# A change to a kernel

A Trainium2 kernel in Tile for eight cores. Each change is traced through the code before it is run; then its result is given, and at the end why.

## The inputs

From the reference program:

~~~python
kernel_name = 'mk_seq_preln_d1_jaxref_r8_f1b352'
~~~

The reference program's inputs, by name, type and shape, before any split over the cores:

~~~text
L0_attn_x: bfloat16 [8, 512, 128]
L0_attn_g: bfloat16 [1]
L0_attn_uv_w: bfloat16 [640, 128]
L0_attn_gamma: bfloat16 [2, 128]
L0_attn_beta: bfloat16 [2, 128]
L0_attn_w_rel: bfloat16 [255]
L0_attn_o_w: bfloat16 [128, 256]
L0_attn_res_scale: bfloat16 [128]
L0_ffn_gamma: bfloat16 [128]
L0_ffn_beta: bfloat16 [128]
L0_ffn_Wr: bfloat16 [128, 8]
L0_ffn_br: bfloat16 [8]
L0_ffn_W1: bfloat16 [8, 128, 512]
L0_ffn_b1: bfloat16 [8, 512]
L0_ffn_W2: bfloat16 [8, 512, 128]
L0_ffn_b2: bfloat16 [8, 128]
~~~

## The kernel

This version passes the check below.

~~~python
import contextlib
import numpy as np
import ml_dtypes
import concourse.bass as bass
import concourse.tile as tile
from concourse import mybir
from concourse.kernels.custom_comms.mesh import tile_mesh_allgather_device
BF = mybir.dt.bfloat16
F32 = mybir.dt.float32
U32 = mybir.dt.uint32
ACT = mybir.ActivationFunctionType
OP = mybir.AluOpType
AX = mybir.AxisListType
PS = bass.MemoryType.PSUM
ENG = mybir.EngineType
EPS = 1e-5
RMS_FLOOR = 1e-5
def input_shard_spec():
    return {"L0_attn_x": (("core_a", "core_b", "hbm"), None, None)}
def _rope_tables():
    half = 64
    f = (10000.0 ** (np.arange(half) / half)).astype(np.float32)
    col = np.arange(512)
    pos = (col // 256) * 256 + 2 * (col % 128) + (col % 256) // 128
    ang = (pos[None, :].astype(np.float32) * f[:, None]).astype(np.float32).astype(np.float64)
    c, s = np.cos(ang), np.sin(ang)
    t = np.concatenate([np.concatenate([c, c], 0), np.concatenate([-s, s], 0)], 1)
    return t.astype(ml_dtypes.bfloat16)
def kernel(tc: tile.TileContext, ins: dict, outs: list) -> None:
    nc = tc.nc
    out = outs[0]
    x_d = ins["L0_attn_x"]
    rope_d = nc.inline_tensor(_rope_tables(), name="rope_tab")
    with contextlib.ExitStack() as st:
        cst = st.enter_context(tc.tile_pool(name="cst", bufs=1))
        wrk = st.enter_context(tc.tile_pool(name="wrk", bufs=2))
        hbuf = st.enter_context(tc.tile_pool(name="hbuf", bufs=6))
        ps = st.enter_context(tc.tile_pool(name="ps", bufs=4, space=PS))
        psy = st.enter_context(tc.tile_pool(name="psy", bufs=2, space=PS))
        psm = st.enter_context(tc.tile_pool(name="psm", bufs=2, space=PS))
        dram = st.enter_context(tc.tile_pool(name="dram", bufs=1, space=bass.MemoryType.DRAM))
        st.enter_context(tc.manual_schedule())
        ones = cst.tile([128, 128], BF, name="ones")
        nc.vector.memset(ones[:], 1.0)
        junk = cst.tile([128, 512], BF, name="junk")
        nc.vector.memset(junk[:], 0.0)
        vecs = cst.tile([128, 128], BF, name="vecs")
        nc.vector.memset(vecs[:], 0.0)
        mhalf = cst.tile([128, 4], F32, name="mhalf")
        nc.vector.memset(mhalf[:], -0.5)
        iot = cst.tile([128, 8], F32, name="iot")
        for i in range(8):
            nc.vector.memset(iot[:, i:i + 1], float(i))
        ident = cst.tile([128, 128], BF, name="ident")
        nc.gpsimd.affine_select(out=ident[:], in_=ones[:], pattern=[[-1, 128]], compare_op=OP.is_equal, fill=0.0, base=0, channel_multiplier=1)
        anti = cst.tile([128, 128], BF, name="anti")
        nc.gpsimd.affine_select(out=anti[:], in_=ones[:], pattern=[[1, 128]], compare_op=OP.is_equal, fill=0.0, base=-127, channel_multiplier=1)
        warm_ps = psy.tile([128, 512], F32, name="warm_ps", tag="y")
        def warm(n, cols=512):
            for _ in range(n):
                nc.tensor.matmul(warm_ps[:, 0:cols], lhsT=junk[:, 0:128], rhs=junk[:, 0:cols], start=True, stop=True)
        def row(ap):
            return ap.rearrange("(o d) -> o d", o=1)
        xt = cst.tile([128, 4, 128], BF, name="xt")
        nc.sync.dma_start(out=xt[:].rearrange("p (h t) d -> p h (t d)", h=2), in_=x_d[0].rearrange("(h p t) d -> p h (t d)", h=2, t=2))
        uvn = cst.tile([128, 5, 128], BF, name="uvn")
        nc.scalar.dma_start(out=uvn[:], in_=ins["L0_attn_uv_w"].rearrange("(p t) d -> p t d", t=5))
        nc.scalar.preload_act_table_set("silu_and_others")
        g_b = cst.tile([128, 1], BF, name="g_b")
        nc.scalar.dma_start(out=g_b[:], in_=row(ins["L0_attn_g"][:]).to_broadcast([128, 1]))
        rope = cst.tile([128, 2, 512], BF, name="rope")
        nc.scalar.dma_start(out=rope[:], in_=rope_d[:, :].rearrange("p (a l) -> p a l", a=2))
        gb = cst.tile([4, 128], BF, name="gb")
        nc.sync.dma_start(out=gb[0:2, :], in_=ins["L0_attn_gamma"][:, :])
        nc.sync.dma_start(out=gb[2:4, :], in_=ins["L0_attn_beta"][:, :])
        wpad = dram.tile([512], BF, name="wpad")
        wr_d = ins["L0_attn_w_rel"]
        nc.sync.dma_start(out=wpad[0:255], in_=wr_d[:])
        nc.sync.dma_start(out=wpad[255:512].rearrange("(p o) -> p o", o=1), in_=wr_d[254:255].rearrange("(p o) -> p o", o=1).to_broadcast([257, 1]))
        rs_b = cst.tile([128, 128], BF, name="rs_b")
        nc.sync.dma_start(out=rs_b[:], in_=row(ins["L0_attn_res_scale"][:]).to_broadcast([128, 128]))
        w1 = [cst.tile([128, 2, 512], BF, name=f"w1_{i}") for i in range(4)]
        w2 = [cst.tile([128, 8, 128], BF, name=f"w2_{i}") for i in range(4)]
        def load_w1(i):
            nc.sync.dma_start(out=w1[i][:], in_=ins["L0_ffn_W1"][2 * i:2 * i + 2].rearrange("e h f -> h e f"))
        def load_w2(i):
            nc.sync.dma_start(out=w2[i][:].rearrange("p (e c) h -> p e (c h)", e=2), in_=ins["L0_ffn_W2"][2 * i:2 * i + 2].rearrange("e (p c) h -> p e (c h)", c=4))
        own = cst.tile([128, 256], BF, name="own")
        nc.sync.dma_start(out=own[:], in_=ins["L0_attn_o_w"][:, :])
        hank = cst.tile([128, 258], BF, name="hank")
        nc.sync.dma_start(out=hank[:], in_=bass.AP(tensor=wpad[:].tensor, offset=wpad[:].offset, ap=[[2, 128], [1, 258]]))
        load_w1(0)
        b1b = cst.tile([128, 8, 4], BF, name="b1b")
        nc.sync.dma_start(out=b1b[:], in_=ins["L0_ffn_b1"].rearrange("e (p c) -> p e c", c=4))
        nc.sync.dma_start(out=vecs[36:37, :], in_=row(ins["L0_ffn_gamma"][:]))
        nc.sync.dma_start(out=vecs[37:38, :], in_=row(ins["L0_ffn_beta"][:]))
        nc.sync.dma_start(out=vecs[64:72, :], in_=ins["L0_ffn_b2"][:, :])
        wr = cst.tile([128, 8], BF, name="wr")
        nc.sync.dma_start(out=wr[:], in_=ins["L0_ffn_Wr"][:, :])
        br_b = cst.tile([128, 8], BF, name="br_b")
        nc.sync.dma_start(out=br_b[:], in_=row(ins["L0_ffn_br"][:]).to_broadcast([128, 8]))
        load_w2(0)
        for i in range(1, 4):
            load_w1(i)
            load_w2(i)
        st1 = cst.tile([128, 4, 6], F32, name="st1")
        mv1 = cst.tile([128, 4, 2], F32, name="mv1")
        vf = cst.tile([128, 2, 2], F32, name="vf")
        ve = cst.tile([128, 4], F32, name="ve")
        r2 = cst.tile([128, 4], F32, name="r2")
        rs1 = cst.tile([128, 4], F32, name="rs1")
        nb1 = cst.tile([128, 4], F32, name="nb1")
        xn = cst.tile([128, 4, 128], BF, name="xn")
        xnT = cst.tile([128, 512], BF, name="xnT")
        wt = cst.tile([128, 640], BF, name="wt")
        wsw = cst.tile([128, 128], BF, name="wsw")
        g_f = cst.tile([128, 1], F32, name="g_f")
        vg = cst.tile([128, 8], F32, name="vg")
        def bns(t):
            nc.vector.bn_stats(out=st1[:, t, :], in_=xt[:, t, :])
        def bna(t):
            nc.vector.bn_aggr(out=mv1[:, t, :], in_=st1[:, t, :])
        def rms_in(h):
            var = mv1[:, 2 * h:2 * h + 2, 1]
            nc.vector.tensor_scalar(out=vf[:, h, :], in0=var, scalar1=EPS * RMS_FLOOR * RMS_FLOOR, scalar2=None, op0=OP.max)
            nc.gpsimd.tensor_tensor(out=r2[:, 2 * h:2 * h + 2], in0=vf[:, h, :], in1=mhalf[:, 0:2], op=OP.pow)
        warm(6)
        wtp = ps.tile([128, 5, 128], BF, name="wtp", tag="mm")
        for t in range(5):
            nc.tensor.transpose(wtp[:, t, :], uvn[:, t, :], ident[:])
        vgp = psm.tile([128, 8], F32, name="vgp", tag="ms")
        nc.tensor.matmul(vgp[:, 0:4], lhsT=gb[:], rhs=ident[0:4, 0:4], start=True, stop=True)
        nc.tensor.matmul(vgp[0:64, 4:8], lhsT=gb[:, 64:128], rhs=ident[0:4, 0:4], start=True, stop=True)
        nc.tensor.matmul(vgp[64:128, 4:8], lhsT=gb[:, 0:64], rhs=ident[0:4, 0:4], start=True, stop=True)
        bns(0)
        bns(1)
        bns(2)
        bna(0)
        bna(1)
        rms_in(0)
        bns(3)
        nc.vector.tensor_copy(g_f[:], g_b[:])
        bna(2)
        bna(3)
        rms_in(1)
        nc.vector.tensor_copy(vg[:], vgp[:])
        wtv = wt[:].rearrange("d (p t) -> d t p", t=5)
        nc.scalar.activation(wtv[:, :, 102:128], wtp[:, :, 102:128], ACT.Copy, scale=g_f[:, 0:1])
        nc.scalar.activation(wtv[:, :, 0:102], wtp[:, :, 0:102], ACT.Copy, scale=g_f[:, 0:1])
        nc.gpsimd.tensor_copy(wsw[:, 0:64], wt[:, 576:640])
        nc.gpsimd.tensor_copy(wsw[:, 64:128], wt[:, 512:576])
        warm(3, 256)
        for h in range(2):
            xnp = ps.tile([128, 256], BF, name="xnp", tag="mm")
            for m in range(2):
                t = 2 * h + m
                nc.vector.tensor_scalar(out=xn[:, t, :], in0=xt[:, t, :], scalar1=mv1[:, t, 0:1], scalar2=r2[:, t:t + 1], op0=OP.subtract, op1=OP.mult)
                nc.tensor.transpose(xnp[:, m * 128:(m + 1) * 128], xn[:, t, :], ident[:])
            warm(1, 256)
            if h == 0:
                nc.scalar.copy(xnT[:, 0:256], xnp[:])
            else:
                nc.vector.tensor_copy(xnT[:, 256:512], xnp[:])
        nc.vector.tensor_scalar(out=ve[:], in0=mv1[:, :, 1], scalar1=EPS, scalar2=None, op0=OP.add)
        sa = cst.tile([128, 2, 512], BF, name="sa")
        for n in range(2):
            p = ps.tile([128, 512], F32, name="pj", tag="mm")
            w_ = wt[:, 512:640] if n == 0 else wsw[:]
            for h in range(2):
                nc.tensor.matmul(p[:, 256 * h:256 * h + 256], lhsT=w_, rhs=xnT[:, 256 * h:256 * h + 256], start=True, stop=True)
            nc.scalar.activation(sa[:, n, :], p[:], ACT.Silu)
        y1 = cst.tile([128, 4, 128], F32, name="y1")
        pre = cst.tile([128, 4, 128], F32, name="pre")
        def residual(h, part):
            hs = slice(2 * h, 2 * h + 2)
            if part == 0:
                for t in (2 * h, 2 * h + 1):
                    nc.gpsimd.tensor_scalar(out=y1[:, t, :], in0=xt[:, t, :], scalar1=rs1[:, t:t + 1], scalar2=nb1[:, t:t + 1], op0=OP.mult, op1=OP.add)
            else:
                nc.gpsimd.tensor_tensor(out=y1[:, hs], in0=y1[:, hs], in1=rs_b[:].unsqueeze(1).to_broadcast([128, 2, 128]), op=OP.mult)
                nc.gpsimd.tensor_tensor(out=pre[:, hs], in0=y1[:, hs], in1=xt[:, hs], op=OP.add)
        kr = cst.tile([128, 512], BF, name="kr")
        rt = cst.tile([128, 2, 2, 512], BF, name="rt")
        def rope_aff(eng, z, n, lo=0, hi=512):
            eng.tensor_scalar(out=rt[:, z, n, lo:hi], in0=sa[:, n, lo:hi], scalar1=vg[:, 4 * n + z:4 * n + z + 1], scalar2=vg[:, 4 * n + 2 + z:4 * n + 3 + z], op0=OP.mult, op1=OP.add)
        def rope_mul(eng, z, n, lo=0, hi=512):
            o = rt[:, z, n, lo:hi]
            eng.tensor_tensor(out=o, in0=o, in1=rope[:, n, lo:hi], op=OP.mult)
        w254 = cst.tile([128, 1], F32, name="w254")
        hd = cst.tile([128, 258], BF, name="hd")
        rope_aff(nc.gpsimd, 0, 0, 0, 256)
        rope_aff(nc.gpsimd, 0, 1, 0, 256)
        rope_mul(nc.gpsimd, 0, 0, 0, 256)
        rope_aff(nc.vector, 1, 0)
        rope_aff(nc.vector, 1, 1)
        rope_mul(nc.vector, 1, 0)
        rope_mul(nc.vector, 1, 1)
        rope_mul(nc.vector, 0, 1, 0, 256)
        nc.vector.tensor_tensor(out=kr[:], in0=rt[:, 1, 0, :], in1=rt[:, 1, 1, :], op=OP.add)
        rope_aff(nc.vector, 0, 0, 256, 512)
        rope_aff(nc.vector, 0, 1, 256, 512)
        rope_mul(nc.vector, 0, 0, 256, 512)
        rope_mul(nc.vector, 0, 1, 256, 512)
        nc.gpsimd.tensor_copy(w254[:], hank[:, 257:258])
        nc.gpsimd.tensor_tensor(out=rs1[:], in0=ve[:], in1=mhalf[:], op=OP.pow)
        nc.vector.tensor_scalar(out=hd[:], in0=hank[:], scalar1=w254[:, 0:1], scalar2=None, op0=OP.subtract)
        nc.vector.scalar_tensor_tensor(out=nb1[:], in0=mv1[:, :, 0], scalar=-1.0, in1=rs1[:], op0=OP.mult, op1=OP.mult)
        rb1 = cst.tile([128, 32], BF, name="rb1")
        b1f = cst.tile([128, 8, 4], F32, name="b1f")
        residual(0, 0)
        residual(0, 1)
        nc.gpsimd.tensor_copy(b1f[:], b1b[:])
        nc.gpsimd.tensor_scalar(out=rb1[:], in0=b1f[:].rearrange("p e c -> p (e c)"), scalar1=1.0, scalar2=0.0, op0=OP.mult, op1=OP.max)
        residual(1, 0)
        residual(1, 1)
        v = cst.tile([128, 4, 256], BF, name="v")
        u = cst.tile([128, 2, 2, 256], BF, name="u")
        for k in range(2):
            p = ps.tile([128, 2, 256], F32, name="pv", tag="mm")
            for m in range(2):
                t = 2 * k + m
                nc.tensor.matmul(p[:, m, :], lhsT=xnT[:, t * 128:(t + 1) * 128], rhs=wt[:, 256:512], start=True, stop=True)
            nc.scalar.activation(v[:, 2 * k:2 * k + 2, :], p[:], ACT.Silu)
        def uproj(h):
            p = ps.tile([128, 2, 256], F32, name="pu", tag="mm")
            for k in range(2):
                nc.tensor.matmul(p[:, k, :], lhsT=wt[:, 128 * k:128 * k + 128], rhs=xnT[:, 256 * h:256 * h + 256], start=True, stop=True)
            nc.scalar.activation(u[:, h], p[:], ACT.Silu)
        uproj(0)
        owp = psm.tile([128, 2, 128], BF, name="owp", tag="ms")
        for k in range(2):
            nc.tensor.transpose(owp[:, k, :], own[:, 128 * k:128 * k + 128], ident[:])
        owT = cst.tile([128, 2, 128], BF, name="owT")
        nc.scalar.copy(owT[:], owp[:])
        every = cst.tile([128, 2, 8, 256], BF, name="every")
        mine = cst.tile([128, 2, 2, 128], BF, name="mine")
        vt = cst.tile([128, 72], F32, name="vt")
        def qk(hf, jp, ker):
            qs = rt[:, 0, :, 256 * hf:256 * hf + 256]
            p = ps.tile([128, 2, 256], F32, name="qk", tag="mm")
            for m in range(2):
                js = slice((2 * jp + m) * 128, (2 * jp + m) * 128 + 128)
                corr = [(ti, 1 - ti + m) for ti in range(2)] if hf == 1 and jp == 0 else []
                nc.tensor.matmul(p[:, m, :], lhsT=kr[:, js], rhs=qs[:, 0, :], start=True, stop=False, skip_group_check=True)
                nc.tensor.matmul(p[:, m, :], lhsT=kr[:, js], rhs=qs[:, 1, :], start=False, stop=not corr, skip_group_check=True)
                for n, (ti, c0) in enumerate(corr):
                    nc.tensor.matmul(p[:, m, ti * 128:ti * 128 + 128], lhsT=hd[:, c0:c0 + 255:2], rhs=anti[:], start=False, stop=n == 1, skip_group_check=True)
            r = wrk.tile([128, 2, 256], BF, name="r")
            nc.scalar.activation(r[:], p[:], ACT.Relu, bias=w254[:, 0:1])
            return r
        def square(r, ker, jp, act=False):
            if act:
                nc.scalar.activation(ker[:, 2 * jp:2 * jp + 2, :], r[:], ACT.Square)
                return
            nc.vector.tensor_tensor(out=ker[:, 2 * jp:2 * jp + 2, :], in0=r[:], in1=r[:], op=OP.mult)
        def av_tile():
            return [ps.tile([128, 256], F32, name="av", tag="mm") for _ in range(2)]
        def av_mm(av, ker, jp, first):
            for ec in range(2):
                for jt in (2 * jp, 2 * jp + 1):
                    nc.tensor.matmul(av[ec][:], lhsT=v[:, jt, ec * 128:(ec + 1) * 128], rhs=ker[:, jt, :], start=first and jt == 2 * jp, stop=(not first) and jt == 2 * jp + 1)
        def gate(hf, av):
            zz = wrk.tile([128, 2, 256], BF, name="zz")
            for ec in range(2):
                gate_part(hf, av, zz, ec)
            return zz
        def gate_part(hf, av, zz, ec):
                nc.vector.scalar_tensor_tensor(out=zz[:, ec], in0=av[ec][:], scalar=1.0 / 128.0, in1=u[:, hf, ec], op0=OP.mult, op1=OP.mult)
        def o_mm(zz):
            o = ps.tile([128, 2, 128], F32, name="o", tag="mm")
            for m in range(2):
                for ec in range(2):
                    nc.tensor.matmul(o[:, m, :], lhsT=zz[:, ec, m * 128:(m + 1) * 128], rhs=owT[:, ec, :], start=ec == 0, stop=ec == 1)
            return o
        def ln2_stats(hf, o):
            x1 = wrk.tile([128, 2, 128], F32, name="x1")
            st2 = wrk.tile([128, 2, 6], F32, name="st2")
            mv2 = wrk.tile([128, 2, 2], F32, name="mv2")
            vin = wrk.tile([128, 2, 2], F32, name="vin")
            rr = wrk.tile([128, 2, 2], F32, name="rr")
            nc.vector.tensor_tensor(out=x1[:], in0=o[:], in1=pre[:, 2 * hf:2 * hf + 2, :], op=OP.add)
            for m in range(2):
                nc.vector.bn_stats(out=st2[:, m, :], in_=x1[:, m, :])
            for m in range(2):
                nc.vector.bn_aggr(out=mv2[:, m, :], in_=st2[:, m, :])
            nc.vector.tensor_scalar(out=vin[:, 1, :], in0=mv2[:, :, 1], scalar1=1.0 + EPS, scalar2=EPS * EPS, op0=OP.mult, op1=OP.add)
            lo = wrk.tile([128, 2, 2], F32, name="lo")
            nc.scalar.activation(lo[:, 1, :], vin[:, 1, :], ACT.Ln)
            nc.scalar.activation(rr[:, 1, :], lo[:, 1, :], ACT.Exp, scale=-0.5)
            nc.vector.tensor_scalar(out=vin[:, 0, :], in0=mv2[:, :, 1], scalar1=EPS, scalar2=None, op0=OP.add)
            nc.gpsimd.tensor_tensor(out=rr[:, 0, :], in0=vin[:, 0, :], in1=mhalf[:, 0:2], op=OP.pow)
            return x1, mv2, rr
        def ln2_norm(x1, mv2, rr):
            z2 = wrk.tile([128, 2, 128], BF, name="z2")
            for m in range(2):
                nc.vector.tensor_scalar(out=z2[:, m, :], in0=x1[:, m, :], scalar1=mv2[:, m, 0:1], scalar2=rr[:, 1, m:m + 1], op0=OP.subtract, op1=OP.mult)
            return z2
        x2 = cst.tile([128, 512], BF, name="x2")
        def ln2_tr(hf, z2):
            zp = psm.tile([128, 256], BF, name="zp", tag="ms")
            for m in range(2):
                nc.tensor.transpose(zp[:, m * 128:(m + 1) * 128], z2[:, m, :], ident[:])
            xs = x2[:, 256 * hf:256 * hf + 256]
            nc.vector.tensor_scalar(out=xs, in0=zp[:], scalar1=vt[:, 36:37], scalar2=vt[:, 37:38], op0=OP.mult, op1=OP.add)
            return xs
        def out_base(x1, mv2, rr):
            nb = wrk.tile([128, 2, 2], F32, name="nb")
            base = wrk.tile([128, 2, 128], F32, name="base")
            nc.gpsimd.tensor_tensor(out=nb[:, 0, :], in0=mv2[:, :, 0], in1=rr[:, 0, :], op=OP.mult)
            nc.gpsimd.tensor_scalar(out=nb[:, 0, :], in0=nb[:, 0, :], scalar1=-1.0, scalar2=0.0, op0=OP.mult, op1=OP.add)
            nc.gpsimd.tensor_scalar(out=nb[:, 1, :], in0=rr[:, 0, :], scalar1=1.0, scalar2=1.0, op0=OP.add, op1=OP.mult)
            for m in range(2):
                nc.gpsimd.tensor_scalar(out=base[:, m, :], in0=x1[:, m, :], scalar1=nb[:, 1, m:m + 1], scalar2=nb[:, 0, m:m + 1], op0=OP.mult, op1=OP.add)
            return base
        def router_mm(x2T):
            lg = psm.tile([128, 2, 8], F32, name="lg", tag="ms")
            for m in range(2):
                nc.tensor.matmul(lg[:, m, :], lhsT=x2T[:, m * 128:(m + 1) * 128], rhs=wr[:], start=True, stop=True)
            return lg
        def router_a(lg):
            ls = wrk.tile([128, 2, 8], F32, name="ls")
            nc.vector.tensor_tensor(out=ls[:], in0=lg[:], in1=br_b[:].unsqueeze(1).to_broadcast([128, 2, 8]), op=OP.add)
            t8 = wrk.tile([128, 2, 8], F32, name="t8")
            for m in range(2):
                nc.vector.max(out=t8[:, m, :], in_=ls[:, m, :])
            sh = wrk.tile([128, 2, 8], F32, name="sh")
            nc.vector.tensor_tensor(out=sh[:], in0=ls[:], in1=t8[:, :, 0:1].to_broadcast([128, 2, 8]), op=OP.subtract)
            return ls, t8, sh
        def router_e(ls, t8, sh):
            ex = wrk.tile([128, 2, 8], F32, name="ex")
            nc.scalar.activation(ex[:], sh[:], ACT.Exp)
            return ls, t8, ex
        def router_b(ls, t8, ex):
            i8 = wrk.tile([128, 2, 8], U32, name="i8")
            for m in range(2):
                nc.vector.max_index(out=i8[:, m, :], in_max=t8[:, m, :], in_values=ls[:, m, :])
            sm = wrk.tile([128, 2], F32, name="sm")
            nc.vector.tensor_reduce(out=sm[:], in_=ex[:], axis=AX.X, op=OP.add)
            eq = wrk.tile([128, 2, 2, 8], F32, name="eq")
            nc.vector.tensor_tensor(out=eq[:], in0=i8[:, :, 0:2].unsqueeze(3).to_broadcast([128, 2, 2, 8]), in1=iot[:].unsqueeze(1).unsqueeze(1).to_broadcast([128, 2, 2, 8]), op=OP.is_equal)
            rc = wrk.tile([128, 2], F32, name="rc")
            nc.vector.reciprocal(rc[:], sm[:])
            se = wrk.tile([128, 2, 8], F32, name="se")
            nc.vector.tensor_tensor(out=se[:], in0=eq[:, :, 0, :], in1=eq[:, :, 1, :], op=OP.add)
            pr = wrk.tile([128, 2, 8], F32, name="pr")
            nc.vector.tensor_tensor(out=pr[:], in0=ex[:], in1=rc[:].unsqueeze(2).to_broadcast([128, 2, 8]), op=OP.mult)
            s = wrk.tile([128, 2, 8], F32, name="s")
            nc.vector.tensor_tensor(out=s[:], in0=se[:], in1=pr[:], op=OP.mult)
            sb = wrk.tile([128, 2, 8], BF, name="sb")
            nc.gpsimd.tensor_copy(sb[:], s[:])
            return s, sb
        ke = cst.tile([8, 128], BF, name="ke")
        def vec_tr():
            vtp = psm.tile([128, 128], BF, name="vtp", tag="ms")
            nc.tensor.transpose(vtp[:], vecs[:], ident[:])
            return vtp
        c0 = cst.tile([128, 8], F32, name="c0")
        ct = cst.tile([128, 8], F32, name="ct")
        ctot = cst.tile([128, 1], F32, name="ctot")
        kt = cst.tile([128, 8], BF, name="kt")
        def c0_tile():
            return psm.tile([128, 8], F32, name="c0p", tag="ms")
        def consts_mm(c0p, es):
            for e in es:
                for c in range(4):
                    nc.tensor.matmul(c0p[:, e:e + 1], lhsT=w2[e // 2][:, (e % 2) * 4 + c, :], rhs=rb1[:, e * 4 + c:e * 4 + c + 1], start=(c == 0), stop=(c == 3))
        def consts_a(c0p):
            nc.scalar.copy(c0[:], c0p[:])
            nc.gpsimd.tensor_tensor(out=ct[:], in0=c0[:], in1=vt[:, 64:72], op=OP.add)
        def consts_b():
            cs = cst.tile([128, 8], F32, name="cs")
            nc.scalar.activation(cs[:], ct[:], ACT.Copy, accum_out=ctot[:])
            nc.gpsimd.tensor_scalar(out=kt[:], in0=c0[:], scalar1=ctot[:, 0:1], scalar2=-1.0, op0=OP.subtract, op1=OP.mult)
        def consts_c():
            kp = psm.tile([8, 128], BF, name="kp", tag="ms")
            nc.tensor.transpose(kp[:], kt[:], ident[:])
            nc.scalar.copy(ke[:], kp[:])
        hw = st.enter_context(tc.tile_pool(name="hw", bufs=3))
        class Group:
            def __init__(self, half, e, dve):
                self.half, self.e, self.dve = half, e, dve
                self.wide = half == 2
                self.lo = 256 if half == 1 else 0
                self.n = 512 if self.wide else 256
                self.tiles = list(range(self.lo // 128, (self.lo + self.n) // 128))
                self.hT = self.hp = self.y = None
            def up(self, c2):
                if c2 == 0:
                    self.hT = (hw if self.wide else hbuf).tile([128, 4, self.n], BF, name="hTw" if self.wide else "hT")
                e, n = self.e, self.n
                if self.wide:
                    dst = [ps.tile([128, 512], F32, name="hpw", tag="mm")[:] for _ in range(2)]
                else:
                    hp = ps.tile([128, 2, 256], F32, name="hp", tag="mm")
                    dst = [hp[:, 0, :], hp[:, 1, :]]
                for m in range(2):
                    c = 2 * c2 + m
                    nc.tensor.matmul(dst[m], lhsT=w1[e // 2][:, e % 2, c::4], rhs=x2[:, self.lo:self.lo + n], start=True, stop=True)
                for m in range(2):
                    c = 2 * c2 + m
                    b = b1f[:, e, c:c + 1]
                    if c in self.dve:
                        nc.vector.tensor_scalar(out=self.hT[:, c, :], in0=dst[m], scalar1=b, scalar2=0.0, op0=OP.add, op1=OP.max)
                    else:
                        nc.scalar.activation(self.hT[:, c, :], dst[m], ACT.Relu, bias=b)
            def down(self, i2):
                y = psy.tile([128, 2, 128], F32, name="y", tag="y")
                e = self.e
                for m in range(2):
                    i = 2 * i2 + m
                    for c in range(4):
                        nc.tensor.matmul(y[:, m, :], lhsT=self.hT[:, c, i * 128:(i + 1) * 128], rhs=w2[e // 2][:, (e % 2) * 4 + c, :], start=c == 0, stop=c == 3)
                for m in range(2):
                    t = self.tiles[2 * i2 + m]
                    left[t] -= 1
                    if left[t] == 0:
                        dst = mine[:, t // 2, t % 2, :]
                    else:
                        na = wrk.tile([128, 128], F32, name=f"acc{t}")
                        dst = na[:]
                    nc.vector.scalar_tensor_tensor(out=dst, in0=y[:, m, :], scalar=S[t // 2][:, t % 2, e:e + 1], in1=acc[t], op0=OP.mult, op1=OP.add)
                    acc[t] = dst
        def s_tr(sb):
            sp = psm.tile([8, 2, 128], BF, name="sp", tag="ms")
            for m in range(2):
                nc.tensor.transpose(sp[:, m, :], sb[:, m, :], ident[:])
            sT = wrk.tile([8, 2, 128], BF, name="sT")
            nc.vector.tensor_copy(sT[:], sp[:])
            return sT
        def const_term(hf, sT):
            cp = psm.tile([128, 2, 128], F32, name="cp", tag="ms")
            na = wrk.tile([128, 2, 128], F32, name="accc")
            for m in range(2):
                nc.tensor.matmul(cp[:, m, :], lhsT=sT[:, m, :], rhs=ke[:], start=True, stop=True)
            for m in range(2):
                t = 2 * hf + m
                nc.vector.tensor_tensor(out=na[:, m, :], in0=cp[:, m, :], in1=acc[t], op=OP.add)
                acc[t] = na[:, m, :]
        def gather(hf):
            tile_mesh_allgather_device(
                tc, every[:, hf], mine[:, hf].rearrange("p t d -> p (t d)"),
                "R p f -> S p R f", replica_groups=[list(range(8))])
            od = out.rearrange("r (h p t) d -> h p r (t d)", h=2, t=2)
            for q in range(2):
                nc.sync.dma_start(out=od[hf][:, 4 * q:4 * q + 4, :], in_=every[:, hf, 4 * q:4 * q + 4, :])
        kerA = wrk.tile([128, 4, 256], BF, name="ker")
        kerB = wrk.tile([128, 4, 256], BF, name="ker")
        rA0 = qk(0, 0, kerA)
        rA1 = qk(0, 1, kerA)
        square(rA0, kerA, 0)
        uproj(1)
        rB1 = qk(1, 1, kerB)
        nc.scalar.preload_act_table_set("natural_log_exp_and_others")
        square(rB1, kerB, 1, act=True)
        vtp = vec_tr()
        square(rA1, kerA, 1)
        nc.vector.tensor_copy(vt[:], vtp[:, 0:72])
        avA = av_tile()
        av_mm(avA, kerA, 0, True)
        av_mm(avA, kerA, 1, False)
        rB0 = qk(1, 0, kerB)
        zA = wrk.tile([128, 2, 256], BF, name="zz")
        gate_part(0, avA, zA, 0)
        gate_part(0, avA, zA, 1)
        oA = o_mm(zA)
        lA = ln2_stats(0, oA)
        square(rB0, kerB, 0)
        avB = av_tile()
        av_mm(avB, kerB, 1, True)
        c0p = c0_tile()
        consts_mm(c0p, range(4))
        av_mm(avB, kerB, 0, False)
        z2A = ln2_norm(*lA)
        ln2_tr(0, z2A)
        consts_mm(c0p, range(4, 8))
        consts_a(c0p)
        zB = wrk.tile([128, 2, 256], BF, name="zz")
        gate_part(1, avB, zB, 0)
        gate_part(1, avB, zB, 1)
        bA = out_base(*lA)
        S = [None, None]
        acc = [bA[:, 0, :], bA[:, 1, :], None, None]
        left = [8, 8, 8, 8]
        G = [Group(0, e, ()) for e in range(2)] + [Group(0, 2, (1,))] + [Group(2, e, (1,)) for e in range(3, 8)] + [Group(1, e, (1,)) for e in range(3)]
        G[0].up(0)
        G[0].up(1)
        lgA = router_mm(x2[:, 0:256])
        oB = o_mm(zB)
        RA = router_a(lgA)
        RA = router_e(*RA)
        G[1].up(0)
        lB = ln2_stats(1, oB)
        G[1].up(1)
        S[0], sbA = router_b(*RA)
        z2B = ln2_norm(*lB)
        consts_b()
        warm(3, 256)
        G[2].up(0)
        warm(3, 256)
        G[2].up(1)
        bB = out_base(*lB)
        acc[2], acc[3] = bB[:, 0, :], bB[:, 1, :]
        ln2_tr(1, z2B)
        consts_c()
        G[0].down(0)
        lgB = router_mm(x2[:, 256:512])
        RB = router_a(lgB)
        G[3].up(0)
        G[1].down(0)
        G[3].up(1)
        RB = router_e(*RB)
        sTA = s_tr(sbA)
        G[2].down(0)
        def interleave(up, down, hook=None):
            for k in range(2):
                if up is not None:
                    up.up(k)
                if down.wide:
                    down.down(k)
                elif k == 1:
                    down.down(0)
                if hook is not None and k == 0:
                    hook()
        box = {}
        def hook2():
            S[1], box["sbB"] = router_b(*RB)
        def hook3():
            const_term(0, sTA)
        def hook4():
            box["sTB"] = s_tr(box["sbB"])
        def hook5():
            const_term(1, box["sTB"])
        hook2()
        hooks = {3: hook3, 4: hook4, 5: hook5}
        for n in range(3, len(G)):
            interleave(G[n + 1] if n + 1 < len(G) else None, G[n], hooks.get(n))
            if n == 7:
                gather(0)
        gather(1)
~~~

## The check

Each version is built for the chip and then run in the instruction-level simulator with its race detector on. The run must end, and the outputs must be finite and agree with the reference within bounds. A version can fail by a data race, a semaphore race, a deadlock, NaN or inf, wrong values, a read of memory that it has not written, or a refusal by the build. The simulator fills memory that was never written with NaN and refuses most reads of bytes that still belong to an earlier tile. Tile gives a tile its slot at its first write; tiles of one tag take their slots in the order in which the code first writes them, while other ready work may be reordered; a deadlock over slots is found when the kernel is built.

## Change 1, to the kernel above

~~~diff
--- before.py
+++ after.py
@@ -272,29 +272,34 @@
                 for ec in range(2):
                     nc.tensor.matmul(o[:, m, :], lhsT=zz[:, ec, m * 128:(m + 1) * 128], rhs=owT[:, ec, :], start=ec == 0, stop=ec == 1)
             return o
-        def ln2_stats(hf, o):
-            x1 = wrk.tile([128, 2, 128], F32, name="x1")
-            st2 = wrk.tile([128, 2, 6], F32, name="st2")
-            mv2 = wrk.tile([128, 2, 2], F32, name="mv2")
-            vin = wrk.tile([128, 2, 2], F32, name="vin")
-            rr = wrk.tile([128, 2, 2], F32, name="rr")
-            nc.vector.tensor_tensor(out=x1[:], in0=o[:], in1=pre[:, 2 * hf:2 * hf + 2, :], op=OP.add)
-            for m in range(2):
-                nc.vector.bn_stats(out=st2[:, m, :], in_=x1[:, m, :])
-            for m in range(2):
-                nc.vector.bn_aggr(out=mv2[:, m, :], in_=st2[:, m, :])
-            nc.vector.tensor_scalar(out=vin[:, 1, :], in0=mv2[:, :, 1], scalar1=1.0 + EPS, scalar2=EPS * EPS, op0=OP.mult, op1=OP.add)
-            lo = wrk.tile([128, 2, 2], F32, name="lo")
-            nc.scalar.activation(lo[:, 1, :], vin[:, 1, :], ACT.Ln)
-            nc.scalar.activation(rr[:, 1, :], lo[:, 1, :], ACT.Exp, scale=-0.5)
-            nc.vector.tensor_scalar(out=vin[:, 0, :], in0=mv2[:, :, 1], scalar1=EPS, scalar2=None, op0=OP.add)
-            nc.gpsimd.tensor_tensor(out=rr[:, 0, :], in0=vin[:, 0, :], in1=mhalf[:, 0:2], op=OP.pow)
-            return x1, mv2, rr
-        def ln2_norm(x1, mv2, rr):
-            z2 = wrk.tile([128, 2, 128], BF, name="z2")
-            for m in range(2):
-                nc.vector.tensor_scalar(out=z2[:, m, :], in0=x1[:, m, :], scalar1=mv2[:, m, 0:1], scalar2=rr[:, 1, m:m + 1], op0=OP.subtract, op1=OP.mult)
-            return z2
+        class LN2:
+            def __init__(self, hf, o):
+                self.hf, self.o = hf, o
+                self.x1 = wrk.tile([128, 2, 128], F32, name="x1")
+                self.st2 = wrk.tile([128, 2, 6], F32, name="st2")
+                self.mv2 = wrk.tile([128, 2, 2], F32, name="mv2")
+                self.vin = wrk.tile([128, 2, 2], F32, name="vin")
+                self.rr = wrk.tile([128, 2, 2], F32, name="rr")
+                self.lo = wrk.tile([128, 2], F32, name="lo")
+                self.z2 = wrk.tile([128, 2, 128], BF, name="z2")
+            def res(self, m):
+                nc.vector.tensor_tensor(out=self.x1[:, m, :], in0=self.o[:, m, :], in1=pre[:, 2 * self.hf + m, :], op=OP.add)
+            def stats(self):
+                for m in range(2):
+                    nc.vector.bn_stats(out=self.st2[:, m, :], in_=self.x1[:, m, :])
+                for m in range(2):
+                    nc.vector.bn_aggr(out=self.mv2[:, m, :], in_=self.st2[:, m, :])
+                var = self.mv2[:, :, 1]
+                nc.vector.tensor_scalar(out=self.vin[:, 1, :], in0=var, scalar1=1.0 + EPS, scalar2=EPS * EPS, op0=OP.mult, op1=OP.add)
+                nc.vector.tensor_scalar(out=self.vin[:, 0, :], in0=var, scalar1=EPS, scalar2=None, op0=OP.add)
+            def rstd(self):
+                nc.scalar.activation(self.lo[:], self.vin[:, 1, :], ACT.Ln)
+                nc.scalar.activation(self.rr[:, 1, :], self.lo[:], ACT.Exp, scale=-0.5)
+            def rstd_outer(self):
+                nc.gpsimd.tensor_tensor(out=self.rr[:, 0, :], in0=self.vin[:, 0, :], in1=mhalf[:, 0:2], op=OP.pow)
+            def norm(self):
+                for m in range(2):
+                    nc.vector.tensor_scalar(out=self.z2[:, m, :], in0=self.x1[:, m, :], scalar1=self.mv2[:, m, 0:1], scalar2=self.rr[:, 1, m:m + 1], op0=OP.subtract, op1=OP.mult)
         x2 = cst.tile([128, 512], BF, name="x2")
         def ln2_tr(hf, z2):
             zp = psm.tile([128, 256], BF, name="zp", tag="ms")
@@ -303,7 +308,8 @@
             xs = x2[:, 256 * hf:256 * hf + 256]
             nc.vector.tensor_scalar(out=xs, in0=zp[:], scalar1=vt[:, 36:37], scalar2=vt[:, 37:38], op0=OP.mult, op1=OP.add)
             return xs
-        def out_base(x1, mv2, rr):
+        def out_base(ln):
+            x1, mv2, rr = ln.x1, ln.mv2, ln.rr
             nb = wrk.tile([128, 2, 2], F32, name="nb")
             base = wrk.tile([128, 2, 128], F32, name="base")
             nc.gpsimd.tensor_tensor(out=nb[:, 0, :], in0=mv2[:, :, 0], in1=rr[:, 0, :], op=OP.mult)
@@ -317,38 +323,38 @@
             for m in range(2):
                 nc.tensor.matmul(lg[:, m, :], lhsT=x2T[:, m * 128:(m + 1) * 128], rhs=wr[:], start=True, stop=True)
             return lg
-        def router_a(lg):
-            ls = wrk.tile([128, 2, 8], F32, name="ls")
-            nc.vector.tensor_tensor(out=ls[:], in0=lg[:], in1=br_b[:].unsqueeze(1).to_broadcast([128, 2, 8]), op=OP.add)
-            t8 = wrk.tile([128, 2, 8], F32, name="t8")
-            for m in range(2):
-                nc.vector.max(out=t8[:, m, :], in_=ls[:, m, :])
-            sh = wrk.tile([128, 2, 8], F32, name="sh")
-            nc.vector.tensor_tensor(out=sh[:], in0=ls[:], in1=t8[:, :, 0:1].to_broadcast([128, 2, 8]), op=OP.subtract)
-            return ls, t8, sh
-        def router_e(ls, t8, sh):
-            ex = wrk.tile([128, 2, 8], F32, name="ex")
-            nc.scalar.activation(ex[:], sh[:], ACT.Exp)
-            return ls, t8, ex
-        def router_b(ls, t8, ex):
-            i8 = wrk.tile([128, 2, 8], U32, name="i8")
-            for m in range(2):
-                nc.vector.max_index(out=i8[:, m, :], in_max=t8[:, m, :], in_values=ls[:, m, :])
-            sm = wrk.tile([128, 2], F32, name="sm")
-            nc.vector.tensor_reduce(out=sm[:], in_=ex[:], axis=AX.X, op=OP.add)
-            eq = wrk.tile([128, 2, 2, 8], F32, name="eq")
-            nc.vector.tensor_tensor(out=eq[:], in0=i8[:, :, 0:2].unsqueeze(3).to_broadcast([128, 2, 2, 8]), in1=iot[:].unsqueeze(1).unsqueeze(1).to_broadcast([128, 2, 2, 8]), op=OP.is_equal)
-            rc = wrk.tile([128, 2], F32, name="rc")
-            nc.vector.reciprocal(rc[:], sm[:])
-            se = wrk.tile([128, 2, 8], F32, name="se")
-            nc.vector.tensor_tensor(out=se[:], in0=eq[:, :, 0, :], in1=eq[:, :, 1, :], op=OP.add)
-            pr = wrk.tile([128, 2, 8], F32, name="pr")
-            nc.vector.tensor_tensor(out=pr[:], in0=ex[:], in1=rc[:].unsqueeze(2).to_broadcast([128, 2, 8]), op=OP.mult)
-            s = wrk.tile([128, 2, 8], F32, name="s")
-            nc.vector.tensor_tensor(out=s[:], in0=se[:], in1=pr[:], op=OP.mult)
-            sb = wrk.tile([128, 2, 8], BF, name="sb")
-            nc.gpsimd.tensor_copy(sb[:], s[:])
-            return s, sb
+        class Router:
+            def __init__(self, lg):
+                self.lg = lg
+                t = lambda n, sh=(128, 2, 8), d=F32: wrk.tile(list(sh), d, name=n)
+                self.ls, self.t8, self.sh, self.ex, self.se, self.pr, self.s = [t(n) for n in ("ls", "t8", "sh", "ex", "se", "pr", "s")]
+                self.sm, self.rc = t("sm", (128, 2)), t("rc", (128, 2))
+                self.i8 = t("i8", d=U32)
+                self.eq = t("eq", (128, 2, 2, 8))
+                self.sb = t("sb", d=BF)
+            def logits(self):
+                nc.vector.tensor_tensor(out=self.ls[:], in0=self.lg[:], in1=br_b[:].unsqueeze(1).to_broadcast([128, 2, 8]), op=OP.add)
+            def top(self):
+                for m in range(2):
+                    nc.vector.max(out=self.t8[:, m, :], in_=self.ls[:, m, :])
+            def shift(self):
+                nc.vector.tensor_tensor(out=self.sh[:], in0=self.ls[:], in1=self.t8[:, :, 0:1].to_broadcast([128, 2, 8]), op=OP.subtract)
+            def exp(self):
+                nc.scalar.activation(self.ex[:], self.sh[:], ACT.Exp)
+            def index(self):
+                for m in range(2):
+                    nc.vector.max_index(out=self.i8[:, m, :], in_max=self.t8[:, m, :], in_values=self.ls[:, m, :])
+            def total(self):
+                nc.vector.tensor_reduce(out=self.sm[:], in_=self.ex[:], axis=AX.X, op=OP.add)
+            def recip(self):
+                nc.vector.reciprocal(self.rc[:], self.sm[:])
+            def select(self):
+                nc.vector.tensor_tensor(out=self.eq[:], in0=self.i8[:, :, 0:2].unsqueeze(3).to_broadcast([128, 2, 2, 8]), in1=iot[:].unsqueeze(1).unsqueeze(1).to_broadcast([128, 2, 2, 8]), op=OP.is_equal)
+                nc.gpsimd.tensor_tensor(out=self.se[:], in0=self.eq[:, :, 0, :], in1=self.eq[:, :, 1, :], op=OP.add)
+                nc.gpsimd.tensor_tensor(out=self.pr[:], in0=self.se[:], in1=self.ex[:], op=OP.mult)
+            def weights(self):
+                nc.gpsimd.tensor_tensor(out=self.s[:], in0=self.pr[:], in1=self.rc[:].unsqueeze(2).to_broadcast([128, 2, 8]), op=OP.mult)
+                nc.gpsimd.tensor_copy(self.sb[:], self.s[:])
         ke = cst.tile([8, 128], BF, name="ke")
         def vec_tr():
             vtp = psm.tile([128, 128], BF, name="vtp", tag="ms")
@@ -418,7 +424,7 @@
                     else:
                         na = wrk.tile([128, 128], F32, name=f"acc{t}")
                         dst = na[:]
-                    nc.vector.scalar_tensor_tensor(out=dst, in0=y[:, m, :], scalar=S[t // 2][:, t % 2, e:e + 1], in1=acc[t], op0=OP.mult, op1=OP.add)
+                    nc.vector.scalar_tensor_tensor(out=dst, in0=y[:, m, :], scalar=R[t // 2].s[:, t % 2, e:e + 1], in1=acc[t], op0=OP.mult, op1=OP.add)
                     acc[t] = dst
         def s_tr(sb):
             sp = psm.tile([8, 2, 128], BF, name="sp", tag="ms")
@@ -463,54 +469,72 @@
         gate_part(0, avA, zA, 0)
         gate_part(0, avA, zA, 1)
         oA = o_mm(zA)
-        lA = ln2_stats(0, oA)
+        L = [LN2(0, oA), None]
+        L[0].res(0)
+        L[0].res(1)
+        L[0].stats()
+        L[0].rstd()
         square(rB0, kerB, 0)
         avB = av_tile()
         av_mm(avB, kerB, 1, True)
         c0p = c0_tile()
         consts_mm(c0p, range(4))
+        L[0].norm()
         av_mm(avB, kerB, 0, False)
-        z2A = ln2_norm(*lA)
-        ln2_tr(0, z2A)
+        avs = cst.tile([128, 2, 256], BF, name="avs")
+        for ec in range(2):
+            nc.scalar.activation(avs[:, ec, :], avB[ec][:], ACT.Copy, scale=1.0 / 128.0)
+        ln2_tr(0, L[0].z2)
         consts_mm(c0p, range(4, 8))
-        consts_a(c0p)
         zB = wrk.tile([128, 2, 256], BF, name="zz")
-        gate_part(1, avB, zB, 0)
-        gate_part(1, avB, zB, 1)
-        bA = out_base(*lA)
-        S = [None, None]
+        nc.vector.tensor_tensor(out=zB[:], in0=avs[:], in1=u[:, 1], op=OP.mult)
+        L[0].rstd_outer()
+        bA = out_base(L[0])
         acc = [bA[:, 0, :], bA[:, 1, :], None, None]
         left = [8, 8, 8, 8]
-        G = [Group(0, e, ()) for e in range(2)] + [Group(0, 2, (1,))] + [Group(2, e, (1,)) for e in range(3, 8)] + [Group(1, e, (1,)) for e in range(3)]
+        G = [Group(0, 0, ()), Group(0, 1, ())] + [Group(2, e, (1,)) for e in range(2, 7)] + [Group(0, 7, (1,)), Group(1, 7, (1,)), Group(1, 0, (1,)), Group(1, 1, (1,))]
         G[0].up(0)
         G[0].up(1)
-        lgA = router_mm(x2[:, 0:256])
+        R = [Router(router_mm(x2[:, 0:256])), None]
         oB = o_mm(zB)
-        RA = router_a(lgA)
-        RA = router_e(*RA)
+        L[1] = LN2(1, oB)
+        R[0].logits()
+        L[1].res(0)
+        R[0].top()
+        L[1].res(1)
+        R[0].shift()
+        R[0].exp()
+        L[1].stats()
+        L[1].rstd()
+        consts_a(c0p)
         G[1].up(0)
-        lB = ln2_stats(1, oB)
         G[1].up(1)
-        S[0], sbA = router_b(*RA)
-        z2B = ln2_norm(*lB)
-        consts_b()
-        warm(3, 256)
+        R[0].index()
+        R[0].total()
+        L[1].norm()
+        R[0].recip()
+        R[0].select()
+        R[0].weights()
+        warm(6, 256)
+        ln2_tr(1, L[1].z2)
+        L[1].rstd_outer()
+        bB = out_base(L[1])
+        acc[2], acc[3] = bB[:, 0, :], bB[:, 1, :]
+        G[0].down(0)
         G[2].up(0)
-        warm(3, 256)
+        R[1] = Router(router_mm(x2[:, 256:512]))
+        R[1].logits()
+        G[1].down(0)
+        R[1].top()
+        R[1].shift()
+        R[1].exp()
         G[2].up(1)
-        bB = out_base(*lB)
-        acc[2], acc[3] = bB[:, 0, :], bB[:, 1, :]
-        ln2_tr(1, z2B)
-        consts_c()
-        G[0].down(0)
-        lgB = router_mm(x2[:, 256:512])
-        RB = router_a(lgB)
-        G[3].up(0)
-        G[1].down(0)
-        G[3].up(1)
-        RB = router_e(*RB)
-        sTA = s_tr(sbA)
-        G[2].down(0)
+        R[1].index()
+        R[1].total()
+        R[1].recip()
+        R[1].select()
+        R[1].weights()
+        sT = [s_tr(R[0].sb), None]
         def interleave(up, down, hook=None):
             for k in range(2):
                 if up is not None:
@@ -521,18 +545,17 @@
                     down.down(0)
                 if hook is not None and k == 0:
                     hook()
-        box = {}
-        def hook2():
-            S[1], box["sbB"] = router_b(*RB)
         def hook3():
-            const_term(0, sTA)
+            consts_b()
         def hook4():
-            box["sTB"] = s_tr(box["sbB"])
+            consts_c()
+            sT[1] = s_tr(R[1].sb)
         def hook5():
-            const_term(1, box["sTB"])
-        hook2()
-        hooks = {3: hook3, 4: hook4, 5: hook5}
-        for n in range(3, len(G)):
+            const_term(0, sT[0])
+        def hook6():
+            const_term(1, sT[1])
+        hooks = {3: hook3, 4: hook4, 5: hook5, 6: hook6}
+        for n in range(2, len(G)):
             interleave(G[n + 1] if n + 1 < len(G) else None, G[n], hooks.get(n))
             if n == 7:
                 gather(0)
~~~

### Trace

1. Hunks in order.
 - `ln2_stats`/`ln2_norm` become class `LN2`: `wrk` tags x1, st2, mv2, vin, rr, lo (now [128, 2]) and z2; the residual add is split per `m`.
 - `out_base` takes the object.
 - The router functions become `Router`: tags ls, t8, sh, ex, se, pr, s, sm, rc, i8, eq, sb; se, pr and s move to gpsimd.
 - `down` reads `R[t // 2].s`.
 - New `avs` (`cst`, bf16, 1024 bytes per partition) evacuates `avB` on ScalarE; `zB` is formed from it.
 - `consts_a` moves behind `L[1].rstd()`; `G` is redrawn; the warm-ups move; the hooks become 3 to 6; the loop starts at 2.

2. LN2 bytes. `stats` writes both rows of `vin`. `rstd` writes all of `lo` and `rr[:, 1, :]`; `rstd_outer` writes `rr[:, 0, :]`. Readers: `norm` uses row 1, after `rstd`. `out_base` uses row 0, and `L[0].rstd_outer()` stands directly before `bA = out_base(L[0])`, as `L[1].rstd_outer()` does before `bB`. Each tag has two objects and two slots, and slots come at the first write. No byte is read unwritten.

3. The split residual. `res(0)` reads `o[:, 0, :]` on VectorE; could TensorE still be writing `o[:, 1, :]` in the same 2 KiB bank? The Trainium skill's PSUM page says such a pair collides even on disjoint columns. All four matmuls of `o_mm` are traced before `res(0)`, and Tile serializes a same-bank pair of two engines within one tensor, so `res(0)` waits for the later half as well. That closes the collision.

4. Router operands. The list comprehension calls `t(n)` with [128, 2, 8] F32; `sm` and `rc` are [128, 2], `i8` is U32, `eq` [128, 2, 2, 8]. In `select`, `se` and `pr` read only SBUF (`eq`, `se`, `ex`), and in `weights` `rc` is broadcast over 8. GpSimd may not touch PSUM, and none of these is PSUM; `logits`, which reads `lg`, remains on VectorE. The product is (se·ex)·rc instead of se·(ex·rc), the same up to fp32 rounding. Call order for R[0]: logits, top, shift, exp, index, total, recip, select, weights; every input has a writer earlier. R[1] follows the same order.

5. `avs`. `avB[ec]` is PSUM F32, read by ScalarE and written as bf16 to SBUF. The Copy is legal, and Copy is a filler present in every table set, so the preloaded ln/exp set holds it. `avs`, `u[:, 1]` and `zB` are all [128, 2, 256]. `u[:, 1]` comes from `uproj(1)`, traced long before. The factor 1/128 is applied once. One bf16 rounding is added ahead of a product that is rounded to bf16 anyway; it could flip a close router choice, though nothing printed makes that likely.

6. PSUM tag "ms", two slots, with `consts_a` moved. First writes: vgp, owp, vtp, c0p, zp(A), lg(A), zp(B), lg(B), sp, kp, sp, cp, cp. At lg(A), c0p is still live: its reader `nc.scalar.copy(c0[:], c0p[:])` now comes after `R[0].exp()` on ScalarE, and exp depends on lg(A). Does lg(A) need c0p's slot? With strict rotation c0p would have slot 1, zp(A) slot 0 and lg(A) slot 1, which would be a cycle. But Tile allocates from a free pool: zp(A)'s last access is the `tensor_scalar` in `ln2_tr(0, L[0].z2)`, traced before lg(A), so slot 0 is free then. lg(A) takes it without waiting on c0p.

7. Following "ms" on: zp(B) comes after `consts_a` and after `R[0].logits()`, so both slots are releasable. lg(B) follows zp(B)'s reader. `s_tr(R[0].sb)` follows `R[1].logits()`. In hook4 kp is copied by `nc.scalar.copy(ke[:], kp[:])` before the second sp. The cp tiles each finish within their hook. No slot wait reaches forward in program order.

8. PSUM tag "mm", four slots. avB's two tiles have their readers (`avs`) traced before `G[0].up(0)`. G[0]'s hp tiles are drained by their Relus. oB is live only until `L[1].res(1)`, and `G[1].up(0)` comes later. The wide G[2] takes two tiles per `up`, each read at once. Fits.

9. Tag "y": `warm_ps` holds one of two slots until its last matmul, `warm(6, 256)`, which stands before `G[0].down(0)`. The y tiles never need more than one beside it.

10. Group counts. G is: 0 = (half 0, e0), 1 = (half 0, e1), 2 to 6 = wide e2 to e6, 7 = (half 0, e7), 8 to 10 = half 1 with e7, e0, e1. Tiles 0 and 1: 2 + 5 + 1 = 8. Tiles 2 and 3: 5 + 3 = 8. `left` therefore reaches 0 for tiles 0 and 1 in G[7], and `gather(0)` fires right after n = 7; the others end in G[10], ahead of `gather(1)`. Each expert occurs once per tile.
 hT uses: groups 0, 1, 7, 8, 9, 10 are six tiles for six slots; hTw has at most two live of three.

11. Data for wide groups. `G[2].up(0)` reads x2[:, 0:512]; both `ln2_tr` calls precede it. `G[2].down` at n = 2 reads `R[1].s`, written by `R[1].weights()` before the loop; acc[2] and acc[3] are set before `G[0].down(0)`.

12. Hooks. n = 3: `consts_b` reads ct and c0 from `consts_a`. n = 4: `consts_c` transposes kt, then sT[1]. n = 5: `const_term(0)` reads ke and sT[0] after G[5]'s down(0), replacing acc[0] and acc[1]. n = 6: `const_term(1)` runs after down(0), which handled tiles 0 and 1, and before down(1), so acc[2] and acc[3] chain correctly. Each term is added once, before the final writes to `mine`. No caller uses the removed `S`, `box` or `hook2`; `down` now names `R`, bound before its first call.

13. Space: 1 KiB more for `avs` and a smaller `lo`; growth is small.

14. Weighing. The riskiest spot is lg(A) taking a slot while c0p lives on; the traced last read of zp(A) in `ln2_tr(0, L[0].z2)` frees the other slot. A second, weak risk is the extra rounding in `avs`. No certain fault was found, so the forecast is a pass.

Verdict before the run: it passes the check (chance of passing: 82 in 100).

### Result

The version passed the check.

## Why change 1 passed

A near version was refused by the build:

~~~text
AssertionError: tensor_tensor on nc.gpsimd: is_equal with in0 dt.uint32, in1 dt.float32 and out dt.float32 has no Pool-engine datapath: with a floating-point out the Pool engine runs only pow, or add, subtract and mult on floating-point inputs (neuron-cc: NCC_IBIR766 "the Pool engine only supports pow/add/subtract/mult for float TensorTensor", or NCC_IXCG966 / NCC_IXCG083 when in0 is a 32- or 64-bit integer); use nc.vector.tensor_tensor
~~~

From that version to this one:

~~~diff
--- before.py
+++ after.py
@@ -350,5 +350,5 @@
                 nc.vector.reciprocal(self.rc[:], self.sm[:])
             def select(self):
-                nc.gpsimd.tensor_tensor(out=self.eq[:], in0=self.i8[:, :, 0:2].unsqueeze(3).to_broadcast([128, 2, 2, 8]), in1=iot[:].unsqueeze(1).unsqueeze(1).to_broadcast([128, 2, 2, 8]), op=OP.is_equal)
+                nc.vector.tensor_tensor(out=self.eq[:], in0=self.i8[:, :, 0:2].unsqueeze(3).to_broadcast([128, 2, 2, 8]), in1=iot[:].unsqueeze(1).unsqueeze(1).to_broadcast([128, 2, 2, 8]), op=OP.is_equal)
                 nc.gpsimd.tensor_tensor(out=self.se[:], in0=self.eq[:, :, 0, :], in1=self.eq[:, :, 1, :], op=OP.add)
                 nc.gpsimd.tensor_tensor(out=self.pr[:], in0=self.se[:], in1=self.ex[:], op=OP.mult)
~~~

The easiest place to break was `select`, where this change hands elementwise work to GpSimd. The passing version keeps the compare on VectorE: `nc.vector.tensor_tensor(out=self.eq[:], ... op=OP.is_equal)`. Its inputs are `i8`, declared `d=U32`, and `iot`, F32, with an F32 output.

The near version differs in one word, `nc.gpsimd`, and the build refused it. The message gives the rule: with a floating-point output the Pool engine runs only pow, or add, subtract and mult on floating-point inputs. `is_equal` with a uint32 input breaks that on the operation and on the input dtype.

The lines that did move stay inside the rule. `self.se` is an add of two F32 slices of `eq`; `self.pr` and `self.s` are mults of F32 tiles; all lie in SBUF, as GpSimd cannot reach PSUM. `logits`, which reads the PSUM tile `lg`, stays on VectorE.

The remaining structure holds too: `G` gives every tile eight experts, matching `left = [8, 8, 8, 8]`, and tiles 0 and 1 finish in group 7, just before `gather(0)`.

On a chip. No chip run of this version is shown, and a pass in the simulator leaves that open.

The trace in hindsight. The forecast was right, but step 4 covered the deciding place only in part: it checked memory and dtypes of `se`, `pr` and `s`, not which operations Pool allows, and never named the engine of `is_equal`.

Step 9 reaches the right conclusion but is loosely put: "The y tiles never need more than one beside it". `warm(6, 256)` precedes `G[0].down(0)`, so `warm_ps` is finished before the first y tile: no y tile needs a slot beside it, and afterwards both slots serve y.

The group counts of step 10 recount correctly: 2 + 5 + 1 and 5 + 3. The pass settles the doubts about `c0p` holding a "ms" slot and about the bf16 rounding in `avs` for the check's inputs. Step 6's free-pool allocation rested on Tile's described behaviour; the build found no slot deadlock.

To carry over. When elementwise work moves from VectorE to GpSimd, check each moved `tensor_tensor` for operation and dtypes as well as for PSUM operands: with a float output, the build allows Pool's `tensor_tensor` only pow, add, subtract and mult, and the last three pass on float inputs.
